# Normalised cross-attention, top-2 expert gating, and expert transformer layers per batch

A Trainium2 kernel in raw Bass, and a series of changes to it. Each change is traced through the code, then its result is given.

`stage_a` loops over eight batches of four 128-row tiles: VectorE normalises `x`, TensorE forms scores and attention outputs in PSUM, ScalarE takes exponentials and evacuates banks, GpSimd scales rows, and SP stores `x1`, `x2` and `x2T`. `gate` turns the column sums of `x2T` into two expert indices and weights per batch. `stage_b` then loops over the sixteen (batch, expert) pairs, loading expert weights by index, running self-attention with a subtracted maximum and a feed-forward block, and accumulating into `out` through `acc`. The engines run separate instruction streams, and semaphores order the buffers that two of them share, in the loops with thresholds that grow by a fixed amount per trip. Many of these waits protect a buffer that the next batch or pair reuses.

## The inputs

The reference program's inputs, by name, type and shape:

~~~text
x: float32 [8, 512, 256]
ctx_1024: float32 [8, 64, 256]
L0_xattn_W_q: float32 [256, 1024]
L0_xattn_W_k: float32 [256, 64]
L0_xattn_W_v: float32 [256, 64]
L0_xattn_W_o: float32 [1024, 256]
L0_ffn_in_proj_w: float32 [4, 768, 256]
L0_ffn_in_proj_b: float32 [4, 768]
L0_ffn_out_proj_w: float32 [4, 256, 256]
L0_ffn_out_proj_b: float32 [4, 256]
L0_ffn_ln1_w: float32 [4, 256]
L0_ffn_ln1_b: float32 [4, 256]
L0_ffn_lin1_w: float32 [4, 1024, 256]
L0_ffn_lin1_b: float32 [4, 1024]
L0_ffn_lin2_w: float32 [4, 256, 1024]
L0_ffn_lin2_b: float32 [4, 256]
L0_ffn_ln2_w: float32 [4, 256]
L0_ffn_ln2_b: float32 [4, 256]
L0_ffn_gate_w: float32 [4, 256]
L0_ffn_gate_b: float32 [4]
~~~

## The kernel

This version passes the check below. Parts that the changes do not touch are left out, as marked.

~~~python
from contextlib import ExitStack
import concourse.bass as bass
from concourse import mybir
ALU = mybir.AluOpType
ACT = mybir.ActivationFunctionType
X = mybir.AxisListType.X
F32 = mybir.dt.float32
F32R = mybir.dt.float32r
I32 = mybir.dt.int32
P = 128
B, S, D = 8, 512, 256
T = S // P
C = D // P
SC = 64
H = 16
DK = 64
HD = D // H
E = 4
TOPK = 2
PAIRS = B * TOPK
F = 1024
M = F // P
EPS = 1e-5
NEG = -1e9
DMA = 16
def stage_a(nc, dram, x2_dram, x2T_dram, out, keep):
    with ExitStack() as ctx:
        def sb(name, shape, dt=F32):
            return ctx.enter_context(nc.sbuf_tensor(name, shape, dt))
        def sem(name):
            return ctx.enter_context(nc.semaphore(name))
        bank = [ctx.enter_context(nc.psum_tensor(f"a_bank{n}", [P, 512], F32)) for n in range(6, 8)]
        score_banks = [ctx.enter_context(nc.psum_tensor(f"a_scores{n}", [P, H * SC], F32)) for n in range(2)]
        attnT_bank = ctx.enter_context(nc.psum_tensor("a_attnT", [P, M, P], F32))
# ... lines 35 to 44 left out
        G = sb("G", [P, C, H, B, SC])
        VW = sb("VW", [P, M, D])
# ... lines 47 to 59 left out
        var_eps = sb("var_eps_a", [P, 1])
        minus_half = sb("minus_half_a", [P, 1])
        mx = sb("mx", [P, H])
        total = sb("total", [P, H])
        rz = sb("rz", [P, 2, H])
        consts_in = sem("a_consts_in")
        x_in = [sem(f"a_x_in{t}") for t in range(T)]
        kv_mm, kv_sb = sem("a_kv_mm"), sem("a_kv_sb")
        g_mm, g_sb = sem("a_g_mm"), sem("a_g_sb")
        vTb_ready = sem("a_vTb_ready")
        vw_mm, vw_sb = sem("a_vw_mm"), sem("a_vw_sb")
        xn_ready, xnT_mm, xnT_sb = sem("a_xn_ready"), sem("a_xnT_mm"), sem("a_xnT_sb")
        scores_mm = sem("a_scores_mm")
        mask_set = sem("a_mask_set")
        shifted, exped = sem("a_shifted"), sem("a_exped")
        rz_ready, attn_ready = sem("a_rz_ready"), sem("a_attn_ready")
        attnT_mm, attnT_sb = sem("a_attnT_mm"), sem("a_attnT_sb")
        out_mm, x1_ready, x2_ready = sem("a_out_mm"), sem("a_x1_ready"), sem("a_x2_ready")
        x2T_mm, x2T_sb = sem("a_x2T_mm"), sem("a_x2T_sb")
        colsum_done = sem("a_colsum_done")
        tiles_stored, x2T_stored = sem("a_tiles_stored"), sem("a_x2T_stored")
        half_set, var_ready, rstd_ready = sem("a_half_set"), sem("a_var_ready"), sem("a_rstd_ready")
        dve_step = sem("a_dve_step")
        block = ctx.enter_context(nc.Block())
        @block.sync
        def _(sp):
            for dst, src in ((ctxT, dram["ctxT"].rearrange("(c p) n -> p c n", p=P)),
                             (Wk, dram["Wk"].rearrange("(c p) n -> p c n", p=P)),
                             (Wv, dram["Wv"].rearrange("(c p) n -> p c n", p=P)),
                             (WqT, dram["WqT"]), (Wo, dram["Wo"]), (ident, dram["ident"])):
                sp.dma_start(dst[:], src).then_inc(consts_in, DMA)
            for t in range(T):
                sp.dma_start(xt[:, t, :], dram["x"][0, t * P:(t + 1) * P, :]).then_inc(x_in[t], DMA)
            def finish_batch(b, prefetch):
                for t in range(T):
                    rows = slice(t * P, (t + 1) * P)
                    sp.wait_ge(x2_ready, b * T + (t + 1))
                    sp.dma_start(out[bass.ds(b, 1), rows, :].rearrange("o p d -> p (o d)"),
                                 x1[:, t, :]).then_inc(tiles_stored, DMA)
                    sp.dma_start(x2_dram[bass.ds(b, 1), rows, :].rearrange("o p d -> p (o d)"),
                                 x2[:, t, :]).then_inc(tiles_stored, DMA)
                    if prefetch:
                        sp.dma_start(xt[:, t, :], dram["x"][bass.ds(b + 1, 1), rows, :].rearrange(
                            "o p d -> p (o d)")).then_inc(x_in[t], DMA)
                sp.wait_ge(x2T_sb, b * T + T)
                sp.dma_start(x2T_dram[bass.ds(b, 1), :, :, :].rearrange("o p c n -> p (o c) n"),
                             x2T[:]).then_inc(x2T_stored, DMA)
            with sp.Fori(0, B - 1) as b:
                finish_batch(b, True)
            finish_batch(B - 1, False)
            sp.wait_ge(tiles_stored, B * T * 2 * DMA)
            sp.wait_ge(x2T_stored, B * DMA)
        @block.tensor
        def _(pe):
            pe.wait_ge(consts_in, 6 * DMA)
            for n, w in enumerate((Wk, Wv)):
                for c in range(C):
                    last = pe.matmul(bank[n][0:DK, :], w[:, c, :], ctxT[:, c, :], start=(c == 0), stop=(c == C - 1))
# ... lines 118 to 124 left out
                          stop=True).then_inc(g_mm, 1)
            pe.wait_ge(g_sb, C * H)
            with pe.Fori(0, B) as b:
                tile0 = b * T
                def turn_xn(t):
                    pe.wait_ge(xn_ready, tile0 + (t + 1))
                    if t == 0:
                        pe.wait_ge(x2T_sb, tile0)
                    else:
                        pe.wait_ge(xnT_sb, tile0 + t)
                    for c in range(C):
                        last = pe.transpose(turn_bank[:, c * P:(c + 1) * P], xn[:, t % 2, c * P:(c + 1) * P], ident[:])
                    last.then_inc(xnT_mm, 1)
                def scores(t):
                    pe.wait_ge(xnT_sb, tile0 + (t + 1))
                    if t >= 2:
                        pe.wait_ge(shifted, tile0 + (t - 1))
                    else:
                        pe.wait_ge(vw_sb, b * 4 + 2 * (t + 1))
                    for half in range(2):
                        for c in range(C):
                            last = pe.matmul(score_banks[t % 2][:, half * 512:(half + 1) * 512], xnT[:, t % 2, c, :],
                                             G[:, c, half * 8:half * 8 + 8, bass.ds(b, 1), :].rearrange("p h o s -> p h (o s)"),
                                             start=(c == 0), stop=(c == C - 1))
                    last.then_inc(scores_mm, 1)
                def attend(t):
                    pe.wait_ge(attn_ready, tile0 + (t + 1))
                    pe.wait_ge(attnT_sb, tile0 + t)
                    for m in range(M):
                        last = pe.transpose(attnT_bank[:, m, :], attn[:, t % 2, m * P:(m + 1) * P], ident[:])
                    last.then_inc(attnT_mm, 1)
                    pe.wait_ge(attnT_sb, tile0 + (t + 1))
                    pe.wait_ge(x1_ready, tile0 + t)
                    for m in range(M):
                        last = pe.matmul(out_bank[:, 0:D], attnT[:, m, :], VW[:, m, :], start=(m == 0), stop=(m == M - 1))
                    last.then_inc(out_mm, 1)
                def turn_x2(t):
                    pe.wait_ge(x2_ready, tile0 + (t + 1))
                    if t == 0:
                        pe.wait_ge(xnT_sb, tile0 + T)
                    else:
                        pe.wait_ge(x2T_sb, tile0 + t)
                    for c in range(C):
                        last = pe.transpose(turn_bank[:, c * P:(c + 1) * P], x2[:, t, c * P:(c + 1) * P], ident[:])
                    last.then_inc(x2T_mm, 1)
                pe.wait_ge(vTb_ready, b + 1)
                pe.wait_ge(shifted, tile0)
                turn_xn(0)
                for k in range(4):
                    for odd in range(2):
                        last = pe.matmul(score_banks[k // 2][64 * odd:64 * odd + SC, 512 * (k % 2):512 * (k % 2) + 512], vT_b[:],
                                         Wo[:, 4 * k + odd:4 * k + odd + 3:2, :], start=True, stop=True)
                    last.then_inc(vw_mm, 1)
                for t in range(T + 2):
                    if t < T:
# ... lines 180 to 187 left out
        def _(act):
            act.wait_ge(kv_mm, 1)
            act.mul(kT[:], bank[0][0:DK, :], float(DK) ** -0.5).then_inc(kv_sb, 1)
            act.wait_ge(kv_mm, 2)
            act.copy(vT[:].rearrange("p b s -> p (b s)"), bank[1][0:DK, :]).then_inc(kv_sb, 1)
            act.wait_ge(kv_sb, 2)
            for n in range(0, C * H):
                c, h = divmod(n, H)
                act.wait_ge(g_mm, n + 1)
                act.copy(G[:, c, h, :, :].rearrange("p b s -> p (b s)"), bank[n % 2][:]).then_inc(g_sb, 1)
            with act.Fori(0, B) as b:
                tile0 = b * T
                def take_xnT(t):
                    act.wait_ge(xnT_mm, tile0 + (t + 1))
                    if t >= 2:
                        act.wait_ge(scores_mm, tile0 + (t - 1))
                    act.copy(xnT[:, t % 2, :, :].rearrange("p c n -> p (c n)"), turn_bank[:, 0:D]).then_inc(xnT_sb, 1)
                act.wait_ge(vw_mm, b * 4)
                act.copy(vT_b[:], vT[:, bass.ds(b, 1), :].rearrange("p o s -> p (o s)")).then_inc(vTb_ready, 1)
                take_xnT(0)
                for k in range(4):
                    act.wait_ge(vw_mm, b * 4 + (k + 1))
                    act.copy(VW[:, 2 * k:2 * k + 2, :].rearrange("p m d -> p (m d)"),
                             score_banks[k // 2][:, 512 * (k % 2):512 * (k % 2) + 512]).then_inc(vw_sb, 1)
                for t in range(T + 2):
                    if t + 1 < T:
                        take_xnT(t + 1)
                    if t < T:
                        act.wait_ge(shifted, tile0 + (t + 1))
                        act.activation(attn[:, t % 2, :], attn[:, t % 2, :], ACT.Exp).then_inc(exped, 1)
                    if 1 <= t <= T:
                        act.wait_ge(attnT_mm, tile0 + t)
                        if t >= 2:
                            act.wait_ge(out_mm, tile0 + (t - 1))
                        act.copy(attnT[:].rearrange("p m n -> p (m n)"),
                                 attnT_bank[:].rearrange("p m n -> p (m n)")).then_inc(attnT_sb, 1)
                    if t >= 2:
                        act.wait_ge(x2T_mm, tile0 + (t - 1))
                        if t == 2:
                            act.wait_ge(x2T_stored, b * DMA)
                            act.wait_ge(colsum_done, b)
                        act.copy(x2T[:, :, (t - 2) * P:(t - 1) * P],
                                 turn_bank[:, 0:D].rearrange("p (c n) -> p c n", c=C)).then_inc(x2T_sb, 1)
        @block.gpsimd
        def _(pool):
            pool.memset(minus_half[:], -0.5).then_inc(half_set, 1)
            pool.memset(seen[:], 1.0).then_inc(half_set, 1)
            pool.memset(hidden[:], 0.0).then_inc(half_set, 1)
            pool.wait_ge(half_set, 3)
            pool.affine_select(out=seen[:], in_=seen[:], compare_op=ALU.is_ge, fill=0.0, base=0,
                               pattern=[[-1, SC]], channel_multiplier=1).then_inc(mask_set, 1)
            pool.affine_select(out=hidden[:], in_=hidden[:], compare_op=ALU.is_ge, fill=NEG, base=0,
                               pattern=[[-1, SC]], channel_multiplier=1).then_inc(mask_set, 1)
            with pool.Fori(0, B) as b:
                tile0 = b * T
                norms = [0]
                def inverse_root():
                    norms[0] += 1
                    pool.wait_ge(var_ready, b * (2 * T) + norms[0])
                    pool.tensor_tensor(rstd[:], var_eps[:], minus_half[:], ALU.pow).then_inc(rstd_ready, 1)
                inverse_root()
                for t in range(T + 2):
                    if t + 1 < T:
                        inverse_root()
                    if t >= 2:
                        inverse_root()
                    if t >= T:
                        continue
                    pool.wait_ge(rz_ready, tile0 + (t + 1))
                    a = attn[:, t % 2, :].rearrange("p (h s) -> p h s", h=H)
                    pool.tensor_tensor(a, a, rz[:, t % 2, :].unsqueeze(2).to_broadcast([P, H, SC]),
                                       ALU.mult).then_inc(attn_ready, 1)
        STEPS = T * 6 + 2
        @block.vector
        def _(dve):
            dve.wait_ge(mask_set, 2)
            dve.memset(spare[:], 0.0)
            with dve.Fori(0, B) as b:
                tile0 = b * T
                steps, norms = [0], [0]
                def step(ins):
                    steps[0] += 1
                    ins.then_inc(dve_step, 1)
                    dve.wait_ge(dve_step, b * STEPS + steps[0])
                def normalise(dst, src, ready):
                    step(dve.bn_stats(stats[:], src))
                    dve.memset(spare[:], 0.0)
                    step(dve.bn_aggr(mv[:], stats[:]))
                    dve.tensor_scalar(var_eps[:], mv[:, 1:2], EPS, None, ALU.add).then_inc(var_ready, 1)
                    norms[0] += 1
                    dve.wait_ge(rstd_ready, b * (2 * T) + norms[0])
                    dve.tensor_scalar(dst, src, mv[:, 0:1], rstd[:], ALU.subtract, ALU.mult).then_inc(ready, 1)
                def norm_x(t):
                    dve.wait_ge(x_in[t], b * DMA + DMA)
                    if t >= 2:
                        dve.wait_ge(xnT_mm, tile0 + (t - 1))
                    normalise(xn[:, t % 2, :], xt[:, t, :], xn_ready)
                    dve.wait_ge(xn_ready, tile0 + (t + 1))
                def shift(t):
                    a = attn[:, t % 2, :].rearrange("p (h s) -> p h s", h=H)
                    dve.wait_ge(scores_mm, tile0 + (t + 1))
                    if t == 0:
# ... lines 290 to 292 left out
                        src = a
                    else:
                        src = score_banks[t % 2][:].rearrange("p (h s) -> p h s", h=H)
                        if t >= 2:
                            dve.wait_ge(attnT_mm, tile0 + (t - 1))
                    step(dve.tensor_reduce(mx[:], src, X, ALU.max))
                    dve.tensor_tensor(a, src, mx[:].unsqueeze(2).to_broadcast([P, H, SC]),
                                      ALU.subtract).then_inc(shifted, 1)
                def sums(t):
                    dve.wait_ge(exped, tile0 + (t + 1))
                    step(dve.tensor_reduce(total[:], attn[:, t % 2, :].rearrange("p (h s) -> p h s", h=H), X, ALU.add))
                    if t >= 2:
                        dve.wait_ge(attn_ready, tile0 + (t - 1))
                    dve.reciprocal(rz[:, t % 2, :], total[:]).then_inc(rz_ready, 1)
                    dve.wait_ge(rz_ready, tile0 + (t + 1))
                def finish(t):
                    dve.wait_ge(out_mm, tile0 + (t + 1))
                    if t == 0:
                        dve.wait_ge(tiles_stored, tile0 * (2 * DMA))
                    dve.tensor_tensor(x1[:, t, :], out_bank[:, 0:D], xt[:, t, :], ALU.add).then_inc(x1_ready, 1)
                    dve.wait_ge(x1_ready, tile0 + (t + 1))
                    normalise(x2[:, t, :], x1[:, t, :], x2_ready)
                    dve.wait_ge(x2_ready, tile0 + (t + 1))
                norm_x(0)
                for t in range(T + 2):
# ... lines 318 to 323 left out
                    if t < T:
                        sums(t)
                dve.wait_ge(x2T_sb, tile0 + T)
                dve.tensor_reduce(colsum[:, :, bass.ds(b, 1)], x2T[:], X, ALU.add).then_inc(colsum_done, 1)
                assert steps[0] == STEPS
def gate(nc, dram, index_dram, weight_dram, keep):
    with ExitStack() as ctx:
        def sb(name, shape, dt=F32):
            return ctx.enter_context(nc.sbuf_tensor(name, shape, dt))
        logits_ps = ctx.enter_context(nc.psum_tensor("logits_ps", [B, E], F32))
# ... lines 334 to 341 left out
        loaded = ctx.enter_context(nc.semaphore("g_loaded"))
        logits_mm = ctx.enter_context(nc.semaphore("g_logits_mm"))
        step_done = ctx.enter_context(nc.semaphore("g_step_done"))
        exped = ctx.enter_context(nc.semaphore("g_exped"))
        stored = ctx.enter_context(nc.semaphore("g_stored"))
        PRE_EXP, ALL = 4, 18
        block = ctx.enter_context(nc.Block())
        @block.sync
        def _(sp):
            sp.dma_start(gwT[:], dram["gate_wT"].rearrange("(c p) e -> p c e", p=P)).then_inc(loaded, DMA)
            for dst, src in ((gb, dram["gate_b"]), (before, dram["before"]), (number, dram["number"]),
                             (slot_no, dram["slot_no"])):
                sp.dma_start(dst[:], src).then_inc(loaded, DMA)
            sp.wait_ge(step_done, ALL)
            sp.dma_start(index_dram.rearrange("(b k) -> b k", k=TOPK), idx_i[:]).then_inc(stored, DMA)
            sp.dma_start(weight_dram.rearrange("(b k) -> b k", k=TOPK), wts[:]).then_inc(stored, DMA)
            sp.wait_ge(stored, 2 * DMA)
            sp.dma_start(index[:], index_dram.unsqueeze(0)).then_inc(loaded, DMA)
            sp.dma_start(weight[:], weight_dram.unsqueeze(0).to_broadcast([P, PAIRS])).then_inc(loaded, DMA)
            sp.wait_ge(loaded, 7 * DMA)
        @block.tensor
        def _(pe):
            pe.wait_ge(loaded, 5 * DMA)
            for c in range(C):
                last = pe.matmul(logits_ps[:], colsum[:, c, :], gwT[:, c, :], start=(c == 0), stop=(c == C - 1))
            last.then_inc(logits_mm, 1)
        @block.scalar
        def _(act):
            act.wait_ge(step_done, PRE_EXP)
            act.activation(prob[:], prob[:], ACT.Exp).then_inc(exped, 1)
        @block.vector
        def _(dve):
            n = [0]
            def step(ins):
                n[0] += 1
                ins.then_inc(step_done, 1)
                dve.wait_ge(step_done, n[0])
            def over_f(a):
                return a[:].unsqueeze(1).to_broadcast([B, E, E])
            def over_e(a):
                return a[:].unsqueeze(2).to_broadcast([B, E, E])
            def over_k(a):
                return a[:].unsqueeze(1).to_broadcast([B, TOPK, E])
            dve.wait_ge(loaded, 5 * DMA)
            dve.wait_ge(logits_mm, 1)
            step(dve.tensor_scalar(logit[:], logits_ps[:], 1.0 / S, None, ALU.mult))
            step(dve.tensor_tensor(logit[:], logit[:], gb[:], ALU.add))
            step(dve.tensor_reduce(mx[:], logit[:], X, ALU.max))
            step(dve.tensor_scalar(prob[:], logit[:], mx[:], None, ALU.subtract))
            assert n[0] == PRE_EXP
            step(dve.tensor_tensor(wins[:], over_f(logit), over_e(logit), ALU.is_gt))
            step(dve.tensor_tensor(ties[:], over_f(logit), over_e(logit), ALU.is_equal))
            step(dve.tensor_tensor(ties[:], ties[:], before[:], ALU.mult))
            step(dve.tensor_tensor(wins[:], wins[:], ties[:], ALU.add))
            step(dve.tensor_reduce(rank[:], wins[:], X, ALU.add))
            step(dve.tensor_tensor(chosen[:], over_k(rank), slot_no[:], ALU.is_equal))
            step(dve.tensor_tensor(number[:], chosen[:], number[:], ALU.mult))
            step(dve.tensor_reduce(idx_f[:], number[:], X, ALU.add))
            step(dve.tensor_copy(idx_i[:], idx_f[:]))
            dve.wait_ge(exped, 1)
            step(dve.tensor_reduce(total[:], prob[:], X, ALU.add))
            step(dve.reciprocal(total[:], total[:]))
            step(dve.tensor_scalar(prob[:], prob[:], total[:], None, ALU.mult))
            step(dve.tensor_tensor(chosen[:], chosen[:], over_k(prob), ALU.mult))
            step(dve.tensor_reduce(wts[:], chosen[:], X, ALU.add))
            assert n[0] == ALL
HG = 4
GROUPS = H // HG
PT = H // 2
KQ = 3 * HD
SHIFT_ROW = KQ
KC = S // P
HALVES = GROUPS * KC * 2
UNITS = GROUPS * KC * HG
LEAD = 26
RING = 6
def stage_b(nc, dram, x2_dram, x2T_dram, qk_dram, out, keep):
    with ExitStack() as ctx:
        def sb(name, shape, dt=F32):
            return ctx.enter_context(nc.sbuf_tensor(name, shape, dt))
        def sem(name):
            return ctx.enter_context(nc.semaphore(name))
        bank = [ctx.enter_context(nc.psum_tensor(f"b_bank{n}", [P, 512], F32)) for n in range(2)]
        st_banks = [ctx.enter_context(nc.psum_tensor(f"b_st{n}", [P, 2, 512], F32)) for n in range(2)]
        o_bank = ctx.enter_context(nc.psum_tensor("b_o", [P, 512], F32))
        z_bank = ctx.enter_context(nc.psum_tensor("b_z", [P, 512], F32))
# ... lines 428 to 460 left out
        w_pair = sb("w_pair", [P, 1])
        consts_in, zeros_set = sem("b_consts_in"), sem("b_zeros_set")
        qkv_in, x2T_in = sem("b_qkv_in"), sem("b_x2T_in")
        x2_in, acc_in = sem("b_x2_in"), sem("b_acc_in")
        w_out_in, w_1_in, w_2_in = sem("b_w_out_in"), sem("b_w_1_in"), sem("b_w_2_in")
        qk_mm, qk_full, qk_high, qk_low = sem("b_qk_mm"), sem("b_qk_full"), sem("b_qk_high"), sem("b_qk_low")
        qk_out, stacks_in = [sem(f"b_qk_out{u}") for u in range(4)], sem("b_stacks_in")
        v_mm, v_ready = sem("b_v_mm"), sem("b_v_ready")
        max_mm, max_done = sem("b_max_mm"), sem("b_max_done")
        shift_mm, shift_sb, shift_in = sem("b_shift_mm"), sem("b_shift_sb"), sem("b_shift_in")
        st_mm, prob_ready, pv_mm = sem("b_st_mm"), sem("b_prob_ready"), sem("b_pv_mm")
        o_sb, z_mm, o_ready = sem("b_o_sb"), sem("b_z_mm"), sem("b_o_ready")
        proj_mm, r_ready, y1_ready = sem("b_proj_mm"), sem("b_r_ready"), sem("b_y1_ready")
        y1b_ready = sem("b_y1b_ready")
        y1T_mm, y1T_sb = sem("b_y1T_mm"), sem("b_y1T_sb")
        hid_mm, hid_act, hid_dve = sem("b_hid_mm"), sem("b_hid_act"), sem("b_hid_dve")
        ff_mm, ff_taken, acc_ready, stored = sem("b_ff_mm"), sem("b_ff_taken"), sem("b_acc_ready"), sem("b_stored")
        half_set, var_ready, rstd_ready = sem("b_half_set"), sem("b_var_ready"), sem("b_rstd_ready")
        dve_step = sem("b_dve_step")
        block = ctx.enter_context(nc.Block())
        @block.sync
        def _(sp):
            def expert_of(i):
                return sp.value_load(index[:, bass.ds(i, 1)], min_val=0, max_val=E - 1)
            def whole(src, e):
                return src[bass.ds(e, 1)]
            def load_qkv(e, batch):
                sp.dma_start(w_qkv[:], whole(dram["w_qkv"], e).rearrange("o p c n -> p (o c) n")).then_inc(qkv_in, DMA)
                sp.dma_start(b_col[:], whole(dram["b_col"], e).rearrange("o p n -> p (o n)")).then_inc(qkv_in, DMA)
                sp.dma_start(b_v[:], whole(dram["b_v"], e).to_broadcast([P, D])).then_inc(qkv_in, DMA)
                sp.dma_start(x2T[:], x2T_dram[bass.ds(batch, 1)].rearrange("o p c n -> p (o c) n")).then_inc(x2T_in, DMA)
            def load_w_out(e):
                for j in range(HG):
                    sp.dma_start(w_out[32 * j:32 * j + HD, :, :],
                                 whole(dram["w_out"], e)[:, j].rearrange("o p g n -> p (o g) n")).then_inc(w_out_in, DMA)
                sp.dma_start(w_out[HD:HD + 1, 0, :], whole(dram["b_out"], e)).then_inc(w_out_in, DMA)
            def load_w_1(e):
                sp.dma_start(w_1[:], whole(dram["w_1"], e).rearrange("o p c n -> p (o c) n")).then_inc(w_1_in, DMA)
            def load_w_2(e):
                sp.dma_start(w_2[:], whole(dram["w_2"], e).rearrange("o p m n -> p (o m) n")).then_inc(w_2_in, DMA)
                sp.dma_start(rows[:], whole(dram["rows"], e).to_broadcast([P, 5, D])).then_inc(w_2_in, DMA)
            sp.dma_start(spread[:], dram["spread"]).then_inc(consts_in, DMA)
            sp.wait_ge(zeros_set, 2)
            first = expert_of(0)
            load_qkv(first, 0)
            load_w_out(first)
            load_w_1(first)
            load_w_2(first)
            def pair(i, prefetch):
                for u in range(4):
                    sp.wait_ge(qk_high, i * 4 + (u + 1))
                    sp.wait_ge(qk_low, i * 4 + (u + 1))
                    sp.dma_start(qk_dram[u], qk_parts[:, u, :, :].bitcast(F32)).then_inc(qk_out[u], DMA)
                for u in range(4):
                    sp.wait_ge(qk_out[u], i * DMA + DMA)
                    odd = u % 2
                    stack, order = (q_stack, (0, 0, 1)) if u < 2 else (k_stack, (0, 1, 0))
                    for n, part in enumerate(order):
                        row = 64 * odd + HD * n
                        sp.dma_start(stack[row:row + HD, :, :].bitcast(F32),
                                     qk_dram[u, :, part, :].rearrange("(m p) n -> p m n", p=HD)).then_inc(stacks_in, DMA)
                batch = i // TOPK
                sp.wait_ge(r_ready, i * T)
                sp.dma_start(x2[:], x2_dram[bass.ds(batch, 1)].rearrange("o (t p) d -> p (o t) d", p=P)).then_inc(x2_in, DMA)
                sp.wait_ge(stored, i * (T * DMA))
                sp.dma_start(acc[:], out[bass.ds(batch, 1)].rearrange("o (t p) d -> p (o t) d", p=P)).then_inc(acc_in, DMA)
                if prefetch:
                    e = expert_of(i + 1)
                    sp.wait_ge(v_ready, i * T + T)
                for g in range(GROUPS):
                    sp.wait_ge(shift_sb, i * GROUPS + (g + 1))
                    for j in range(HG):
                        row = 64 * (j % 2) + SHIFT_ROW
                        sp.dma_start(q_stack[row:row + 1, 2 * g + j // 2, :].bitcast(F32),
                                     shift[j:j + 1, :].bitcast(F32)).then_inc(shift_in, DMA)
                if prefetch:
                    sp.wait_ge(proj_mm, i * T + T)
                    load_w_out(e)
                    sp.wait_ge(hid_mm, i * M + M)
                    sp.wait_ge(hid_act, i * (M // 2) + M // 2)
                    sp.wait_ge(hid_dve, i * (M // 2) + M // 2)
                    load_qkv(e, (i + 1) // TOPK)
                    load_w_1(e)
                for t in range(T):
                    sp.wait_ge(acc_ready, i * T + (t + 1))
                    sp.dma_start(out[bass.ds(batch, 1), t * P:(t + 1) * P, :].rearrange("o p d -> p (o d)"),
                                 acc[:, t, :]).then_inc(stored, DMA)
                if prefetch:
                    load_w_2(e)
            with sp.Fori(0, PAIRS - 1) as i:
                pair(i, True)
            pair(PAIRS - 1, False)
            sp.wait_ge(stored, PAIRS * T * DMA)
        @block.tensor
        def _(pe):
            pe.wait_ge(zeros_set, 3)
            pe.wait_ge(consts_in, DMA)
            with pe.Fori(0, PAIRS) as i:
                pe.wait_ge(qkv_in, i * (3 * DMA) + 3 * DMA)
                pe.wait_ge(x2T_in, i * DMA + DMA)
                pe.wait_ge(hid_act, i * (M // 2))
                pe.wait_ge(hid_dve, i * (M // 2))
                for u in range(4):
                    for c in range(C):
                        last = pe.matmul(mid[u], w_qkv[:, c, u * P:(u + 1) * P], x2T[:, c, :], start=(c == 0), stop=(c == C - 1))
                    last.then_inc(qk_mm, 1)
                pe.wait_ge(ff_taken, i * T)
                for t in range(T):
                    for c in range(C):
                        last = pe.matmul(side[t][:, 0:D], x2T[:, c, t * P:(t + 1) * P], w_qkv[:, c, 2 * D:3 * D],
                                         start=(c == 0), stop=(c == C - 1))
                    last.then_inc(v_mm, 1)
                pe.wait_ge(v_ready, i * T + T)
                def stack_rows(h, extra):
                    first = 64 * (h % 2)
                    return slice(first, first + KQ + extra)
                def max_unit(u):
                    g, qc, j = u // 16, u % 16 // 4, u % 4
                    h = HG * g + j
                    if u >= 2:
                        pe.wait_ge(max_done, i * UNITS + (u - 1))
                    pe.matmul(bank[u % 2][:], q_stack[stack_rows(h, 0), h // 2, qc * P:(qc + 1) * P],
                              k_stack[stack_rows(h, 0), h // 2, :], start=True, stop=True).then_inc(max_mm, 1)
# ... lines 584 to 590 left out
                def score_half(s):
                    g, kc, half = s // 8, s % 8 // 2, s % 2
                    if s >= 2:
                        pe.wait_ge(prob_ready, i * HALVES + (s - 1))
                    else:
                        pe.wait_ge(qk_full, i * 4 + 4)
                    for n in range(2):
                        h = HG * g + 2 * half + n
                        last = pe.matmul(st_banks[s % 2][:, n, :], k_stack[stack_rows(h, 1), h // 2, kc * P:(kc + 1) * P],
                                         q_stack[stack_rows(h, 1), h // 2, :], start=True, stop=True)
                    last.then_inc(st_mm, 1)
                def times_v(s):
                    g, kc = s // 8, s % 8 // 2
                    pe.wait_ge(prob_ready, i * HALVES + (s + 1))
                    if kc == 0:
                        pe.wait_ge(o_sb, i * GROUPS + g)
                    for j in range(HG):
                        last = pe.matmul(o_bank[32 * j:32 * j + 32, :], v_aug[:, kc, HG * g + j, :],
                                         prob[:, (s - 1 + j // 2) % RING, j % 2, :], start=(kc == 0), stop=(kc == KC - 1))
                    last.then_inc(pv_mm, 1)
                def spread_sums(g):
                    pe.wait_ge(o_sb, i * GROUPS + (g + 1))
                    pe.wait_ge(shift_sb, i * GROUPS + min(g + 3, GROUPS))
                    if g >= 1:
                        pe.wait_ge(o_ready, i * GROUPS + g)
                    pe.matmul(z_bank[:], spread[:], o_raw[:], start=True, stop=True).then_inc(z_mm, 1)
                pe.wait_ge(stacks_in, i * (12 * DMA) + 12 * DMA)
                for u in range(LEAD):
                    max_unit(u)
                turn_max(0)
                for s in range(HALVES):
                    if s % 8 == 0:
                        pe.wait_ge(shift_in, i * (H * DMA) + (s // 8 + 1) * (HG * DMA))
                    score_half(s)
                    for u in range(LEAD + 2 * s, min(LEAD + 2 * s + 2, UNITS)):
# ... lines 626 to 650 left out
                for m in range(M):
                    if m >= 4:
                        if m % 2 == 0:
                            pe.wait_ge(hid_act, i * (M // 2) + (m // 2 - 1))
                        else:
                            pe.wait_ge(hid_dve, i * (M // 2) + (m // 2 - 1))
                    for c in range(C):
                        last = pe.matmul(mid[m % 4], w_1[:, c, m * P:(m + 1) * P], y1T[:, c, :], start=(c == 0), stop=(c == C - 1))
                    last.then_inc(hid_mm, 1)
                pe.wait_ge(w_2_in, i * (2 * DMA) + 2 * DMA)
                pe.wait_ge(hid_act, i * (M // 2) + M // 2)
                pe.wait_ge(hid_dve, i * (M // 2) + M // 2)
                for t in range(T):
                    for m in range(M):
                        last = pe.matmul(side[t][:, 0:D], hidden[:, m, t * P:(t + 1) * P], w_2[:, m, :],
                                         start=(m == 0), stop=(m == M - 1))
                    last.then_inc(ff_mm, 1)
        @block.scalar
        def _(act):
            with act.Fori(0, PAIRS) as i:
                for u in range(4):
                    act.wait_ge(qk_full, i * 4 + (u + 1))
                    act.wait_ge(qk_out[u], i * DMA)
                    act.copy(qk_parts[:, u, 0, :], qk32[:, u % 2, :]).then_inc(qk_high, 1)
                def take_shift(g):
                    act.wait_ge(shift_mm, i * GROUPS + (g + 1))
                    act.wait_ge(shift_in, i * (H * DMA) + g * (HG * DMA))
                    act.copy(shift[:], z_bank[0:HG, :]).then_inc(shift_sb, 1)
                def take_o(g):
                    act.wait_ge(pv_mm, i * (GROUPS * KC) + (g + 1) * KC)
                    if g >= 1:
                        act.wait_ge(z_mm, i * GROUPS + g)
                        act.wait_ge(o_ready, i * GROUPS + g)
                    act.copy(o_raw[:], o_bank[:]).then_inc(o_sb, 1)
                take_shift(0)
                for s in range(HALVES):
                    act.wait_ge(st_mm, i * HALVES + (s + 1))
                    if s >= RING:
                        act.wait_ge(pv_mm, i * (GROUPS * KC) + (s - RING) // 2 + 1)
                    act.activation(prob[:, s % RING, :, :].rearrange("p n q -> p (n q)"),
                                   st_banks[s % 2][:].rearrange("p n q -> p (n q)"), ACT.Exp).then_inc(prob_ready, 1)
                    if s % 8 == 3 and s // 8 + 1 < GROUPS:
                        take_shift(s // 8 + 1)
                    if s % 8 == 1 and s // 8 >= 1:
                        take_o(s // 8 - 1)
                take_o(GROUPS - 1)
                for t in range(T):
                    act.wait_ge(y1T_mm, i * T + (t + 1))
                    act.copy(y1T[:, :, t * P:(t + 1) * P], bank[t % 2][:, 0:D].rearrange("p (c n) -> p c n", c=C)).then_inc(y1T_sb, 1)
                for m in range(0, M, 2):
                    act.wait_ge(hid_mm, i * M + (m + 1))
                    act.activation(hidden[:, m, :], mid[m % 4], ACT.Relu, bias=b_col[:, 4 + m:5 + m]).then_inc(hid_act, 1)
        @block.gpsimd
        def _(pool):
            pool.memset(minus_half[:], -0.5).then_inc(half_set, 1)
            pool.wait_ge(half_set, 1)
            pool.memset(spare_pool[:], 0.0)
            with pool.Fori(0, PAIRS) as i:
                for u in range(4):
                    pool.wait_ge(qk_high, i * 4 + (u + 1))
                    pool.tensor_tensor(qk_parts[:, u, 1, :], qk32[:, u % 2, :], qk_parts[:, u, 0, :].bitcast(F32),
                                       ALU.subtract).then_inc(qk_low, 1)
                def inverse_root(n):
                    pool.wait_ge(var_ready, i * (2 * T) + (n + 1))
                    pool.tensor_tensor(rstd[:], var_eps[:], minus_half[:], ALU.pow).then_inc(rstd_ready, 1)
                inverse_root(0)
                for t in range(T):
                    if t + 1 < T:
                        inverse_root(t + 1)
                    pool.wait_ge(y1_ready, i * T + (t + 1))
                    pool.tensor_tensor(y1_b[:, t, :], y1[:, t, :], rows[:, 0, :], ALU.add).then_inc(y1b_ready, 1)
                for t in range(T):
                    inverse_root(T + t)
        MID_STEPS = GROUPS + T * 4 + T * 5 + 1
        @block.vector
        def _(dve):
# ... lines 727 to 730 left out
            with dve.Fori(0, PAIRS) as i:
                steps, norms = [0], [0]
                def step(ins):
                    steps[0] += 1
                    ins.then_inc(dve_step, 1)
                    dve.wait_ge(dve_step, i * MID_STEPS + steps[0])
                dve.wait_ge(qkv_in, i * (3 * DMA) + 3 * DMA)
                for u in range(4):
# ... lines 739 to 741 left out
                    dve.tensor_scalar(qk32[:, u % 2, :], mid[u], b_col[:, u:u + 1], float(HD) ** -0.5 if u < 2 else 1.0,
                                      ALU.add, ALU.mult).then_inc(qk_full, 1)
                for t in range(T):
                    dve.wait_ge(v_mm, i * T + (t + 1))
                    dve.tensor_tensor(v_aug[:, t, :, 0:HD], side[t][:, 0:D].rearrange("p (h d) -> p h d", h=H),
                                      b_v[:].rearrange("p (h d) -> p h d", h=H), ALU.add).then_inc(v_ready, 1)
                def divide(g):
                    dve.wait_ge(z_mm, i * GROUPS + (g + 1))
                    step(dve.reciprocal(rz[:], z_bank[:]))
                    dve.tensor_tensor(o_norm[:, g, :], o_raw[:], rz[:], ALU.mult).then_inc(o_ready, 1)
                    dve.wait_ge(o_ready, i * GROUPS + (g + 1))
# ... lines 753 to 760 left out
                def normalise(src, dst):
                    step(dve.bn_stats(stats[:], src))
                    dve.memset(spare[:], 0.0)
                    step(dve.bn_aggr(mv[:], stats[:]))
                    dve.tensor_scalar(var_eps[:], mv[:, 1:2], EPS, None, ALU.add).then_inc(var_ready, 1)
                    norms[0] += 1
                    dve.wait_ge(rstd_ready, i * (2 * T) + norms[0])
                    step(dve.tensor_scalar(dst, src, mv[:, 0:1], rstd[:], ALU.subtract, ALU.mult))
                dve.wait_ge(w_2_in, i * (2 * DMA) + 2 * DMA)
                dve.wait_ge(x2_in, i * DMA + DMA)
                for t in range(T):
                    dve.wait_ge(proj_mm, i * T + (t + 1))
                    rt = r[:, t % 2, :]
                    dve.tensor_tensor(rt, mid[t][:, 0:D], x2[:, t, :], ALU.add).then_inc(r_ready, 1)
                    dve.wait_ge(r_ready, i * T + (t + 1))
                    normalise(rt, rt)
                    step(dve.tensor_tensor(rt, rt, rows[:, 1, :], ALU.mult))
# ... lines 778 to 782 left out
                for m in range(1, M, 2):
                    dve.wait_ge(hid_mm, i * M + (m + 1))
                    dve.tensor_scalar(hidden[:, m, :], mid[m % 4], b_col[:, 4 + m:5 + m], 0.0, ALU.add, ALU.max).then_inc(hid_dve, 1)
                dve.wait_ge(acc_in, i * DMA + DMA)
                for t in range(T):
                    dve.wait_ge(ff_mm, i * T + (t + 1))
                    dve.wait_ge(y1b_ready, i * T + (t + 1))
                    rt = r[:, t % 2, :]
                    dve.tensor_tensor(rt, side[t][:, 0:D], y1_b[:, t, :], ALU.add).then_inc(ff_taken, 1)
                    dve.wait_ge(ff_taken, i * T + (t + 1))
                    normalise(rt, rt)
                    step(dve.tensor_tensor(rt, rt, rows[:, 3, :], ALU.mult))
# ... lines 795 to 799 left out
def build(nc, dram, out):
    x2_dram = nc.dram_tensor("x2_scratch", (B, S, D), F32, kind="Internal").ap()
    x2T_dram = nc.dram_tensor("x2T_scratch", (B, P, C, S), F32, kind="Internal").ap()
    qk_dram = nc.dram_tensor("qk_scratch", (4, P, 2, S), F32, kind="Internal").ap()
    index_dram = nc.dram_tensor("index_scratch", (PAIRS,), I32, kind="Internal").ap()
    weight_dram = nc.dram_tensor("weight_scratch", (PAIRS,), F32, kind="Internal").ap()
    with ExitStack() as ctx:
        keep = {name: ctx.enter_context(nc.sbuf_tensor(name, shape, dt)) for name, shape, dt in (
# ... lines 808 to 811 left out
def kernel(**inputs):
# ... lines 813 to 815 left out
    def arr(name):
        return np.asarray(inputs[name])
    iw, ib = arr("L0_ffn_in_proj_w"), arr("L0_ffn_in_proj_b")
    def even_odd(a):
        return a.reshape(E, PT, 2, HD, -1).transpose(0, 2, 1, 3, 4).reshape(E, D, -1)
# ... lines 821 to 848 left out
    dram = {n[3:]: nc.dram_tensor(n, a.shape, mybir.dt.from_np(a.dtype), kind="ExternalInput").ap()
            for n, a in arrays.items()}
    out = nc.dram_tensor("out", (B, S, D), F32, kind="ExternalOutput").ap()
# ... lines 852 to 855 left out
~~~

## The check

Each version is built for the chip and then run in the instruction-level simulator with its race detector on. The run must end, and the outputs must be finite and agree with the reference within bounds. A version can fail by a data race (a PSUM bank conflict among them), a semaphore race, a deadlock, NaN or inf, wrong values, a read of memory that it has not written, or a refusal by the build. The simulator fills memory that was never written with NaN and refuses most reads of bytes that still belong to an earlier tile.

## Change 1, to the kernel above

~~~diff
--- before.py
+++ after.py
@@ -83,6 +83,8 @@
         block = ctx.enter_context(nc.Block())
         @block.sync
         def _(sp):
+            sp.sem_inc(tiles_stored, DMA)
+            sp.sem_inc(x2T_stored, DMA)
             for dst, src in ((ctxT, dram["ctxT"].rearrange("(c p) n -> p c n", p=P)),
                              (Wk, dram["Wk"].rearrange("(c p) n -> p c n", p=P)),
                              (Wv, dram["Wv"].rearrange("(c p) n -> p c n", p=P)),
@@ -107,8 +109,8 @@
             with sp.Fori(0, B - 1) as b:
                 finish_batch(b, True)
             finish_batch(B - 1, False)
-            sp.wait_ge(tiles_stored, B * T * 2 * DMA)
-            sp.wait_ge(x2T_stored, B * DMA)
+            sp.wait_ge(tiles_stored, B * T * 2 * DMA + DMA)
+            sp.wait_ge(x2T_stored, B * DMA + DMA)
         @block.tensor
         def _(pe):
             pe.wait_ge(consts_in, 6 * DMA)
@@ -128,9 +130,7 @@
                 tile0 = b * T
                 def turn_xn(t):
                     pe.wait_ge(xn_ready, tile0 + (t + 1))
-                    if t == 0:
-                        pe.wait_ge(x2T_sb, tile0)
-                    else:
+                    if t >= 1:
                         pe.wait_ge(xnT_sb, tile0 + t)
                     for c in range(C):
                         last = pe.transpose(turn_bank[:, c * P:(c + 1) * P], xn[:, t % 2, c * P:(c + 1) * P], ident[:])
@@ -168,7 +168,6 @@
                         last = pe.transpose(turn_bank[:, c * P:(c + 1) * P], x2[:, t, c * P:(c + 1) * P], ident[:])
                     last.then_inc(x2T_mm, 1)
                 pe.wait_ge(vTb_ready, b + 1)
-                pe.wait_ge(shifted, tile0)
                 turn_xn(0)
                 for k in range(4):
                     for odd in range(2):
@@ -202,7 +201,6 @@
                     if t >= 2:
                         act.wait_ge(scores_mm, tile0 + (t - 1))
                     act.copy(xnT[:, t % 2, :, :].rearrange("p c n -> p (c n)"), turn_bank[:, 0:D]).then_inc(xnT_sb, 1)
-                act.wait_ge(vw_mm, b * 4)
                 act.copy(vT_b[:], vT[:, bass.ds(b, 1), :].rearrange("p o s -> p (o s)")).then_inc(vTb_ready, 1)
                 take_xnT(0)
                 for k in range(4):
@@ -224,8 +222,7 @@
                     if t >= 2:
                         act.wait_ge(x2T_mm, tile0 + (t - 1))
                         if t == 2:
-                            act.wait_ge(x2T_stored, b * DMA)
-                            act.wait_ge(colsum_done, b)
+                            act.wait_ge(x2T_stored, b * DMA + DMA)
                         act.copy(x2T[:, :, (t - 2) * P:(t - 1) * P],
                                  turn_bank[:, 0:D].rearrange("p (c n) -> p c n", c=C)).then_inc(x2T_sb, 1)
         @block.gpsimd
@@ -308,7 +305,7 @@
                 def finish(t):
                     dve.wait_ge(out_mm, tile0 + (t + 1))
                     if t == 0:
-                        dve.wait_ge(tiles_stored, tile0 * (2 * DMA))
+                        dve.wait_ge(tiles_stored, b * (T * 2 * DMA) + DMA)
                     dve.tensor_tensor(x1[:, t, :], out_bank[:, 0:D], xt[:, t, :], ALU.add).then_inc(x1_ready, 1)
                     dve.wait_ge(x1_ready, tile0 + (t + 1))
                     normalise(x2[:, t, :], x1[:, t, :], x2_ready)
@@ -520,9 +517,7 @@
                         sp.dma_start(stack[row:row + HD, :, :].bitcast(F32),
                                      qk_dram[u, :, part, :].rearrange("(m p) n -> p m n", p=HD)).then_inc(stacks_in, DMA)
                 batch = i // TOPK
-                sp.wait_ge(r_ready, i * T)
                 sp.dma_start(x2[:], x2_dram[bass.ds(batch, 1)].rearrange("o (t p) d -> p (o t) d", p=P)).then_inc(x2_in, DMA)
-                sp.wait_ge(stored, i * (T * DMA))
                 sp.dma_start(acc[:], out[bass.ds(batch, 1)].rearrange("o (t p) d -> p (o t) d", p=P)).then_inc(acc_in, DMA)
                 if prefetch:
                     e = expert_of(i + 1)
@@ -545,12 +540,12 @@
                     sp.wait_ge(acc_ready, i * T + (t + 1))
                     sp.dma_start(out[bass.ds(batch, 1), t * P:(t + 1) * P, :].rearrange("o p d -> p (o d)"),
                                  acc[:, t, :]).then_inc(stored, DMA)
+                sp.wait_ge(stored, i * (T * DMA) + T * DMA)
                 if prefetch:
                     load_w_2(e)
             with sp.Fori(0, PAIRS - 1) as i:
                 pair(i, True)
             pair(PAIRS - 1, False)
-            sp.wait_ge(stored, PAIRS * T * DMA)
         @block.tensor
         def _(pe):
             pe.wait_ge(zeros_set, 3)
@@ -558,13 +553,11 @@
             with pe.Fori(0, PAIRS) as i:
                 pe.wait_ge(qkv_in, i * (3 * DMA) + 3 * DMA)
                 pe.wait_ge(x2T_in, i * DMA + DMA)
-                pe.wait_ge(hid_act, i * (M // 2))
-                pe.wait_ge(hid_dve, i * (M // 2))
                 for u in range(4):
                     for c in range(C):
                         last = pe.matmul(mid[u], w_qkv[:, c, u * P:(u + 1) * P], x2T[:, c, :], start=(c == 0), stop=(c == C - 1))
                     last.then_inc(qk_mm, 1)
-                pe.wait_ge(ff_taken, i * T)
+                pe.wait_ge(qk_full, i * 4 + 1)
                 for t in range(T):
                     for c in range(C):
                         last = pe.matmul(side[t][:, 0:D], x2T[:, c, t * P:(t + 1) * P], w_qkv[:, c, 2 * D:3 * D],
@@ -602,7 +595,7 @@
                 def times_v(s):
                     g, kc = s // 8, s % 8 // 2
                     pe.wait_ge(prob_ready, i * HALVES + (s + 1))
-                    if kc == 0:
+                    if kc == 0 and g >= 1:
                         pe.wait_ge(o_sb, i * GROUPS + g)
                     for j in range(HG):
                         last = pe.matmul(o_bank[32 * j:32 * j + 32, :], v_aug[:, kc, HG * g + j, :],
@@ -670,11 +663,11 @@
             with act.Fori(0, PAIRS) as i:
                 for u in range(4):
                     act.wait_ge(qk_full, i * 4 + (u + 1))
-                    act.wait_ge(qk_out[u], i * DMA)
                     act.copy(qk_parts[:, u, 0, :], qk32[:, u % 2, :]).then_inc(qk_high, 1)
                 def take_shift(g):
                     act.wait_ge(shift_mm, i * GROUPS + (g + 1))
-                    act.wait_ge(shift_in, i * (H * DMA) + g * (HG * DMA))
+                    if g >= 1:
+                        act.wait_ge(shift_in, i * (H * DMA) + g * (HG * DMA))
                     act.copy(shift[:], z_bank[0:HG, :]).then_inc(shift_sb, 1)
                 def take_o(g):
                     act.wait_ge(pv_mm, i * (GROUPS * KC) + (g + 1) * KC)
~~~

The change pre-increments `tiles_stored` and `x2T_stored` by `DMA`, offsets their waits, and in both stages removes or replaces waits on an earlier batch or pair. Two things are to be checked: whether every `tiles_stored` and `x2T_stored` threshold still requires all the transfers it guards, and whether the last reads of `x2T`, `turn_bank` and `score_banks` in a batch precede the next batch's writes.

The two `sem_inc` calls put both counters at 16. A batch adds eight stores, 128, to `tiles_stored` and one, 16, to `x2T_stored`. Batch `b` issues its own stores only behind its `x2_ready` and `x2T_sb`, so at `b * (T * 2 * DMA) + DMA` and `b * DMA + DMA` the counters can hold no more than the threshold, and every earlier store is required. The final 1040 and 144 are the full totals.

VectorE passes `dve.wait_ge(x2T_sb, tile0 + T)` and then issues the `colsum` reduction, before the `xn_ready` that the next `turn_xn(0)` awaits, so `turn_bank` has been read. `vTb_ready` follows ScalarE's wait for all four `shifted`, so `score_banks` have been read. ScalarE's own wait for the fourth `vw_mm` of the batch before shows that `vT_b` has been read. `x2T` is rewritten behind the new `x2_ready`, which follows the `colsum` reduction in VectorE's strict FIFO (the Trainium skill, PSUM — Partial Sum Buffer).

In `stage_b`, earlier waits cover the removals: SP's `hid_dve` covers `x2`, its new `stored` covers `acc`, PE's `hid_act` and `hid_dve` cover `mid`, VectorE's `ff_taken` covers `side`, `qkv_in` covers `qk_parts`, and `st_mm` covers `shift`. ScalarE's FIFO covers `o_bank`.

Verdict: it passes the check.

Result: the version passed the check.

## Change 2, to the kernel above

~~~diff
--- before.py
+++ after.py
@@ -149,12 +149,14 @@
                     last.then_inc(scores_mm, 1)
                 def attend(t):
                     pe.wait_ge(attn_ready, tile0 + (t + 1))
-                    pe.wait_ge(attnT_sb, tile0 + t)
+                    if t >= 1:
+                        pe.wait_ge(attnT_sb, tile0 + t)
                     for m in range(M):
                         last = pe.transpose(attnT_bank[:, m, :], attn[:, t % 2, m * P:(m + 1) * P], ident[:])
                     last.then_inc(attnT_mm, 1)
                     pe.wait_ge(attnT_sb, tile0 + (t + 1))
-                    pe.wait_ge(x1_ready, tile0 + t)
+                    if t >= 1:
+                        pe.wait_ge(x1_ready, tile0 + t)
                     for m in range(M):
                         last = pe.matmul(out_bank[:, 0:D], attnT[:, m, :], VW[:, m, :], start=(m == 0), stop=(m == M - 1))
                     last.then_inc(out_mm, 1)
~~~

The change makes `attend` skip its first `attnT_sb` wait and its `x1_ready` wait when `t` is 0. Two things are to be checked: whether the previous batch's last read of `out_bank` by `finish` is ordered before the first matmul of `attend(0)` into it, and whether the previous batch's last copy out of `attnT_bank` is ordered before the transposes of `attend(0)`.

`finish(t)` reads `out_bank` in the addition that raises `x1_ready`, and VectorE executes `dve.wait_ge(x1_ready, tile0 + (t + 1))` before the `normalise` that raises `x2_ready`. Each `turn_x2(t)` waits for `x2_ready` at `tile0 + (t + 1)` and raises `x2T_mm` once; ScalarE waits for that before the copy that raises `x2T_sb`. In the next batch `turn_xn(0)` still executes `pe.wait_ge(x2T_sb, tile0)`, which needs all four copies of the batch before. `turn_xn(0)` stands ahead of the tile loop, so TensorE holds this proof before `attend(0)`: `x1_ready` has reached `b * T`, and the last read of `out_bank` is over.

ScalarE's copy out of `attnT_bank` raises `attnT_sb` once per tile. After its transposes `attend(3)` executes `pe.wait_ge(attnT_sb, tile0 + (t + 1))`, which for batch `b - 1` is `(b - 1) * 4 + 4`, equal to the skipped threshold `b * 4`. TensorE's own stream has therefore already passed that count. In batch 0 both skipped thresholds are zero. No increment changes, so every other wait keeps its count.

Verdict: it passes the check.

Result: the version passed the check.

## Change 3, to the kernel above

~~~diff
--- before.py
+++ after.py
@@ -520,9 +520,7 @@
                         sp.dma_start(stack[row:row + HD, :, :].bitcast(F32),
                                      qk_dram[u, :, part, :].rearrange("(m p) n -> p m n", p=HD)).then_inc(stacks_in, DMA)
                 batch = i // TOPK
-                sp.wait_ge(r_ready, i * T)
                 sp.dma_start(x2[:], x2_dram[bass.ds(batch, 1)].rearrange("o (t p) d -> p (o t) d", p=P)).then_inc(x2_in, DMA)
-                sp.wait_ge(stored, i * (T * DMA))
                 sp.dma_start(acc[:], out[bass.ds(batch, 1)].rearrange("o (t p) d -> p (o t) d", p=P)).then_inc(acc_in, DMA)
                 if prefetch:
                     e = expert_of(i + 1)
@@ -545,6 +543,7 @@
                     sp.wait_ge(acc_ready, i * T + (t + 1))
                     sp.dma_start(out[bass.ds(batch, 1), t * P:(t + 1) * P, :].rearrange("o p d -> p (o d)"),
                                  acc[:, t, :]).then_inc(stored, DMA)
+                sp.wait_ge(stored, i * (T * DMA) + T * DMA)
                 if prefetch:
                     load_w_2(e)
             with sp.Fori(0, PAIRS - 1) as i:
~~~

The change drops the `r_ready` and `stored` waits before the loads of `x2` and `acc`, and adds a wait for all of the pair's `stored` increments after its output stores. Two things are to be checked: whether the previous pair's last read of `x2` is ordered before the new load, and whether its stores to `out` have landed before `acc` is loaded.

The printed read of `x2` is `dve.tensor_tensor(rt, mid[t][:, 0:D], x2[:, t, :], ALU.add)`, which raises `r_ready`. VectorE waits for that count after each of the four tiles, and only later runs the odd-`m` operations that raise `hid_dve`. Every pair except the last has `prefetch` true, and there SP waits for `hid_dve` at `i * (M // 2) + M // 2`, all four of the pair, before it can reach the next pair. When SP issues the load of `x2` for pair `i`, `r_ready` already stands at `i * T`.

A pair's four stores add 64 to `stored`. The new wait stands directly behind them and asks for `i * 64 + 64`; nothing later on that semaphore has been issued, so only the complete set meets it. The next load of `acc` follows in the same SP stream, after the rows of `out` have landed and after the stores have finished reading `acc`. The stores need only `acc_ready`, awaited just before each, so the wait closes no circle. For the last pair it asks for 1024, the value of the remaining final wait.

Verdict: it passes the check.

Result: the version passed the check.

## Change 4, to the kernel above

~~~diff
--- before.py
+++ after.py
@@ -564,7 +564,7 @@
                     for c in range(C):
                         last = pe.matmul(mid[u], w_qkv[:, c, u * P:(u + 1) * P], x2T[:, c, :], start=(c == 0), stop=(c == C - 1))
                     last.then_inc(qk_mm, 1)
-                pe.wait_ge(ff_taken, i * T)
+                pe.wait_ge(qk_full, i * 4 + 1)
                 for t in range(T):
                     for c in range(C):
                         last = pe.matmul(side[t][:, 0:D], x2T[:, c, t * P:(t + 1) * P], w_qkv[:, c, 2 * D:3 * D],
@@ -602,7 +602,7 @@
                 def times_v(s):
                     g, kc = s // 8, s % 8 // 2
                     pe.wait_ge(prob_ready, i * HALVES + (s + 1))
-                    if kc == 0:
+                    if kc == 0 and g >= 1:
                         pe.wait_ge(o_sb, i * GROUPS + g)
                     for j in range(HG):
                         last = pe.matmul(o_bank[32 * j:32 * j + 32, :], v_aug[:, kc, HG * g + j, :],
~~~

The change replaces the `ff_taken` wait before the V matmuls with a wait on the pair's first `qk_full`, and skips the `o_sb` wait in `times_v` for group 0. Two things are to be checked: whether that `qk_full` value implies the previous pair's reads of `side` are finished, and whether its last `take_o` copy of `o_bank` precedes the first `times_v` write.

VectorE reads `side[t]` in the addition that raises `ff_taken`, and after each tile executes `dve.wait_ge(ff_taken, i * T + (t + 1))`. With `t` at 3 in pair `i - 1` that is `i * 4`, the threshold removed from TensorE. A pair raises `qk_full` exactly four times, so `i * 4 + 1` can come only from VectorE's first `qk_full` operation of pair `i`, which stands behind that wait in its stream. The reads of `side` are then finished. All four products into `mid` are issued before the new wait, and VectorE's `qk_full` operations precede its first wait on `v_mm`, so no circle forms.

`take_o(GROUPS - 1)` is ScalarE's last copy of `o_bank` in a pair, and the exponentials of the next pair come later in its stream. `times_v` waits for `prob_ready` at `i * HALVES + (s + 1)`, with 32 increments per pair, so it needs an exponential of pair `i`. ScalarE's queue is a strict FIFO (the Trainium skill, PSUM — Partial Sum Buffer), so the copy precedes that increment. For `g >= 1` the `o_sb` wait remains.

Verdict: it passes the check.

Result: the version passed the check.

## Change 5, to the kernel above

~~~diff
--- before.py
+++ after.py
@@ -63,7 +63,7 @@
         total = sb("total", [P, H])
         rz = sb("rz", [P, 2, H])
         consts_in = sem("a_consts_in")
-        x_in = [sem(f"a_x_in{t}") for t in range(T)]
+        x_in = sem("a_x_in")
         kv_mm, kv_sb = sem("a_kv_mm"), sem("a_kv_sb")
         g_mm, g_sb = sem("a_g_mm"), sem("a_g_sb")
         vTb_ready = sem("a_vTb_ready")
@@ -89,7 +89,7 @@
                              (WqT, dram["WqT"]), (Wo, dram["Wo"]), (ident, dram["ident"])):
                 sp.dma_start(dst[:], src).then_inc(consts_in, DMA)
             for t in range(T):
-                sp.dma_start(xt[:, t, :], dram["x"][0, t * P:(t + 1) * P, :]).then_inc(x_in[t], DMA)
+                sp.dma_start(xt[:, t, :], dram["x"][0, t * P:(t + 1) * P, :]).then_inc(x_in, DMA)
             def finish_batch(b, prefetch):
                 for t in range(T):
                     rows = slice(t * P, (t + 1) * P)
@@ -100,7 +100,7 @@
                                  x2[:, t, :]).then_inc(tiles_stored, DMA)
                     if prefetch:
                         sp.dma_start(xt[:, t, :], dram["x"][bass.ds(b + 1, 1), rows, :].rearrange(
-                            "o p d -> p (o d)")).then_inc(x_in[t], DMA)
+                            "o p d -> p (o d)")).then_inc(x_in, DMA)
                 sp.wait_ge(x2T_sb, b * T + T)
                 sp.dma_start(x2T_dram[bass.ds(b, 1), :, :, :].rearrange("o p c n -> p (o c) n"),
                              x2T[:]).then_inc(x2T_stored, DMA)
@@ -278,7 +278,7 @@
                     dve.wait_ge(rstd_ready, b * (2 * T) + norms[0])
                     dve.tensor_scalar(dst, src, mv[:, 0:1], rstd[:], ALU.subtract, ALU.mult).then_inc(ready, 1)
                 def norm_x(t):
-                    dve.wait_ge(x_in[t], b * DMA + DMA)
+                    dve.wait_ge(x_in, tile0 * DMA + (t + 1) * DMA)
                     if t >= 2:
                         dve.wait_ge(xnT_mm, tile0 + (t - 1))
                     normalise(xn[:, t % 2, :], xt[:, t, :], xn_ready)
@@ -307,8 +307,7 @@
                     dve.wait_ge(rz_ready, tile0 + (t + 1))
                 def finish(t):
                     dve.wait_ge(out_mm, tile0 + (t + 1))
-                    if t == 0:
-                        dve.wait_ge(tiles_stored, tile0 * (2 * DMA))
+                    dve.wait_ge(tiles_stored, tile0 * (2 * DMA))
                     dve.tensor_tensor(x1[:, t, :], out_bank[:, 0:D], xt[:, t, :], ALU.add).then_inc(x1_ready, 1)
                     dve.wait_ge(x1_ready, tile0 + (t + 1))
                     normalise(x2[:, t, :], x1[:, t, :], x2_ready)
@@ -464,7 +463,7 @@
         x2_in, acc_in = sem("b_x2_in"), sem("b_acc_in")
         w_out_in, w_1_in, w_2_in = sem("b_w_out_in"), sem("b_w_1_in"), sem("b_w_2_in")
         qk_mm, qk_full, qk_high, qk_low = sem("b_qk_mm"), sem("b_qk_full"), sem("b_qk_high"), sem("b_qk_low")
-        qk_out, stacks_in = [sem(f"b_qk_out{u}") for u in range(4)], sem("b_stacks_in")
+        qk_out, stacks_in = sem("b_qk_out"), sem("b_stacks_in")
         v_mm, v_ready = sem("b_v_mm"), sem("b_v_ready")
         max_mm, max_done = sem("b_max_mm"), sem("b_max_done")
         shift_mm, shift_sb, shift_in = sem("b_shift_mm"), sem("b_shift_sb"), sem("b_shift_in")
@@ -510,9 +509,9 @@
                 for u in range(4):
                     sp.wait_ge(qk_high, i * 4 + (u + 1))
                     sp.wait_ge(qk_low, i * 4 + (u + 1))
-                    sp.dma_start(qk_dram[u], qk_parts[:, u, :, :].bitcast(F32)).then_inc(qk_out[u], DMA)
+                    sp.dma_start(qk_dram[u], qk_parts[:, u, :, :].bitcast(F32)).then_inc(qk_out, DMA)
                 for u in range(4):
-                    sp.wait_ge(qk_out[u], i * DMA + DMA)
+                    sp.wait_ge(qk_out, i * (4 * DMA) + (u + 1) * DMA)
                     odd = u % 2
                     stack, order = (q_stack, (0, 0, 1)) if u < 2 else (k_stack, (0, 1, 0))
                     for n, part in enumerate(order):
@@ -670,7 +669,8 @@
             with act.Fori(0, PAIRS) as i:
                 for u in range(4):
                     act.wait_ge(qk_full, i * 4 + (u + 1))
-                    act.wait_ge(qk_out[u], i * DMA)
+                    if u == 0:
+                        act.wait_ge(qk_out, i * (4 * DMA))
                     act.copy(qk_parts[:, u, 0, :], qk32[:, u % 2, :]).then_inc(qk_high, 1)
                 def take_shift(g):
                     act.wait_ge(shift_mm, i * GROUPS + (g + 1))
~~~

The change merges the per-tile `x_in` semaphores into one and the four `qk_out` semaphores into one, with cumulative thresholds, and makes `finish` wait on `tiles_stored` for every tile. Two things are to be checked: whether each `x_in` threshold proves that the particular `xt` tile read next has landed, and whether each `qk_out` threshold proves that the particular `qk_dram[u]` has been written.

SP issues four loads of `xt[:, t, :]` one after another with no wait between them, and each now adds 16 to the single `x_in`. In the first batch `norm_x(0)` waits for `tile0 * DMA + (t + 1) * DMA`, which is 16, while up to 64 increments are in flight. A load over 128 partitions runs on 16 DMA engines, each posting its own +1, and two transfers in flight that share a semaphore can fill each other's count (the Trainium skill, DMA: Bandwidth & Descriptors). Four engines that have finished all four loads give 16 while twelve engines still owe their part of the first tile. `bn_stats` may then read `xt` before it has landed. The threshold counts arrivals and names no tile.

`qk_out` has the same fault: SP issues four stores of `qk_parts`, then waits for `i * (4 * DMA) + DMA`, which increments of any of the four can supply before `qk_dram[0]` is complete. `stage_a` runs first, so `x_in` is met first. The added `tiles_stored` waits repeat a count already passed at `t == 0`. The first `x_in` wait does not prove that the tile it guards has landed.

Verdict: it fails with a semaphore race.

Result: the version failed with a semaphore race.

~~~text
SemaphoreRace: DVE (I-637) waits for semaphore $101 a_x_in >= 16, which can be met by SP (I-58) (incremented it to 16) and also by SP (I-61) (incremented it to 64): on hardware the wait may pass after either.
~~~

## Change 6, on top of change 1

~~~diff
--- before.py
+++ after.py
@@ -109,8 +109,8 @@
             with sp.Fori(0, B - 1) as b:
                 finish_batch(b, True)
             finish_batch(B - 1, False)
-            sp.wait_ge(tiles_stored, B * T * 2 * DMA + DMA)
-            sp.wait_ge(x2T_stored, B * DMA + DMA)
+            sp.wait_ge(tiles_stored, B * T * 2 * DMA)
+            sp.wait_ge(x2T_stored, B * DMA)
         @block.tensor
         def _(pe):
             pe.wait_ge(consts_in, 6 * DMA)
@@ -130,7 +130,9 @@
                 tile0 = b * T
                 def turn_xn(t):
                     pe.wait_ge(xn_ready, tile0 + (t + 1))
-                    if t >= 1:
+                    if t == 0:
+                        pe.wait_ge(x2T_sb, tile0)
+                    else:
                         pe.wait_ge(xnT_sb, tile0 + t)
                     for c in range(C):
                         last = pe.transpose(turn_bank[:, c * P:(c + 1) * P], xn[:, t % 2, c * P:(c + 1) * P], ident[:])
@@ -149,12 +151,14 @@
                     last.then_inc(scores_mm, 1)
                 def attend(t):
                     pe.wait_ge(attn_ready, tile0 + (t + 1))
-                    pe.wait_ge(attnT_sb, tile0 + t)
+                    if t >= 1:
+                        pe.wait_ge(attnT_sb, tile0 + t)
                     for m in range(M):
                         last = pe.transpose(attnT_bank[:, m, :], attn[:, t % 2, m * P:(m + 1) * P], ident[:])
                     last.then_inc(attnT_mm, 1)
                     pe.wait_ge(attnT_sb, tile0 + (t + 1))
-                    pe.wait_ge(x1_ready, tile0 + t)
+                    if t >= 1:
+                        pe.wait_ge(x1_ready, tile0 + t)
                     for m in range(M):
                         last = pe.matmul(out_bank[:, 0:D], attnT[:, m, :], VW[:, m, :], start=(m == 0), stop=(m == M - 1))
                     last.then_inc(out_mm, 1)
~~~

The change takes `DMA` off the two final store waits of `stage_a`, restores the `x2T_sb` wait in `turn_xn(0)`, and skips two waits in `attend(0)`. Two things are to be checked: whether the final `tiles_stored` and `x2T_stored` thresholds require every store to have landed, and whether the previous batch's reads of `attnT_bank` and `out_bank` precede the writes of `attend(0)`.

The version it starts from opens SP's stream with `sp.sem_inc(tiles_stored, DMA)` and the same for `x2T_stored`, and both lines stay. Eight batches of eight stores bring `tiles_stored` to 16 + 1024 = 1040, yet the final wait asks for `B * T * 2 * DMA`, 1024. Before the last batch's stores the count is 16 + 7 * 128 = 912, so 112 of that batch's 128 increments suffice. Different mixtures of the eight stores can supply them, and one whole store can still be in flight. `x2T_stored` has a second fault: its wait asks for 128, which the seven earlier stores and the 16 already supply, so the last `x2T` store is not awaited at all. SP reaches the `tiles_stored` wait first.

`attend(3)` waits for `attnT_sb` at `tile0 + 4`, the next batch's `tile0`, so `attnT_bank` is free for `attend(0)`. The restored `x2T_sb` wait follows `x2_ready`, raised behind VectorE's `x1_ready` wait, so `out_bank` is free too.

SP can leave `stage_a`, whose buffers are then released, while a store still reads `x1` or `x2`.

Verdict: it fails with a semaphore race.

Result: the version failed with a semaphore race.

~~~text
SemaphoreRace: SP (I-148) waits for semaphore $129 a_tiles_stored >= 1024, which can be met by SP (I-134) (incremented it to 928), SP (I-135) (incremented it to 944), SP (I-137) (incremented it to 960), SP (I-138) (incremented it to 976), SP (I-140) (incremented it to 992), SP (I-141) (incremented it to 1008), SP (I-143) (incremented it to 1024) and also by SP (I-135) (incremented it to 944), SP (I-137) (incremented it to 960), SP (I-138) (incremented it to 976), SP (I-140) (incremented it to 992), SP (I-141) (incremented it to 1008), SP (I-143) (incremented it to 1024), SP (I-144) (incremented it to 1040): on hardware the wait may pass after either.
~~~

## Change 7, to the kernel above

~~~diff
--- before.py
+++ after.py
@@ -670,11 +670,11 @@
             with act.Fori(0, PAIRS) as i:
                 for u in range(4):
                     act.wait_ge(qk_full, i * 4 + (u + 1))
-                    act.wait_ge(qk_out[u], i * DMA)
                     act.copy(qk_parts[:, u, 0, :], qk32[:, u % 2, :]).then_inc(qk_high, 1)
                 def take_shift(g):
                     act.wait_ge(shift_mm, i * GROUPS + (g + 1))
-                    act.wait_ge(shift_in, i * (H * DMA) + g * (HG * DMA))
+                    if g >= 1:
+                        act.wait_ge(shift_in, i * (H * DMA) + g * (HG * DMA))
                     act.copy(shift[:], z_bank[0:HG, :]).then_inc(shift_sb, 1)
                 def take_o(g):
                     act.wait_ge(pv_mm, i * (GROUPS * KC) + (g + 1) * KC)
~~~

The change removes the scalar engine's `qk_out[u]` wait before it writes `qk_parts`, and skips the `shift_in` wait in `take_shift` for group 0. Two things are to be checked: whether the previous pair's transfers out of `qk_parts` are ordered before the copies that overwrite it, and whether the previous pair's last transfers out of `shift` are ordered before `take_shift(0)`.

Each store out of `qk_parts` adds 16 to `qk_out[u]`. In pair `i - 1` SP executes `sp.wait_ge(qk_out[u], i * DMA + DMA)` for all four `u`, and only later in that pair calls `load_qkv` for the next one. Three of its four loads add 48 to `qkv_in`. VectorE waits in pair `i` for `i * (3 * DMA) + 3 * DMA`, a count that needs them, before it raises any `qk_full` of the pair. ScalarE waits for `qk_full` before each copy into `qk_parts`, and GpSimd waits for `qk_high` in turn. Both writers therefore stand behind all four finished stores.

A pair's sixteen transfers out of `shift` add 256 to `shift_in`. At `s` equal to 24 TensorE waits for `i * (H * DMA) + 4 * (HG * DMA)`, the pair's full 256, and issues the products of `score_half(31)` only after that. ScalarE's last exponential of the pair waits for `st_mm` at `i * HALVES + 32`, which those products raise. `take_shift(0)` of the next pair comes later in ScalarE's stream, so every earlier read of `shift` has ended. Groups 1 to 3 keep their `shift_in` wait.

Verdict: it passes the check.

Result: the version passed the check.
